# Relational graph convolution with masked multi-head attention and a feed-forward layer

A Trainium2 kernel in raw Bass, and a series of changes to it. Each change is traced through the code, then its result is given.

The kernel pads 625 nodes to 640, in five tiles of 128, and counts 10000 edges into `adjT` over 20 windows of 32 nodes. For each window the tensor engine multiplies one-hot rows into bank 0 or 1, and the scalar engine's `store_window` copies the counts out and raises `s_adj`; `all_groups`, when some window has more than six chunks, goes over all windows again, and it ends by raising `s_whole`. The scalar, vector and tensor engines then follow one `schedule`, whose ring units rotate through banks 5, 6 and 7: `s_unit` says that a bank is filled and `s_ufree` that it may be reused. The relation products accumulate in banks 0 to 4 with operands split into high and low parts. Layer normalisation, masked attention with a row maximum and the feed-forward step follow, and only rows below 625 are stored.

## The inputs

The reference program's inputs, by name, type and shape:

~~~text
x: float32 [625, 512]
src: int32 [10000]
dst: int32 [10000]
edge_type_3: int32 [10000]
node_type_3: int32 [625]
L0_gnn_W_rel: float32 [3, 512, 512]
L0_gnn_b_rel: float32 [3, 512]
L0_gnn_W_self: float32 [3, 512, 512]
L0_gnn_b_self: float32 [3, 512]
L1_gnn_W_qkv: float32 [1536, 512]
L1_gnn_b_qkv: float32 [1536]
L1_gnn_W_ff: float32 [512, 512]
L1_gnn_b_ff: float32 [512]
~~~

## The kernel

This version passes the check below. Parts that the changes do not touch are left out, as marked.

~~~python
from contextlib import ExitStack
import concourse.bass as bass
from concourse import mybir
F32 = mybir.dt.float32
F32R = mybir.dt.float32r
F16 = mybir.dt.float16
F8 = mybir.dt.float8e4
U32 = mybir.dt.uint32
I32 = mybir.dt.int32
ALU = mybir.AluOpType
ACT = mybir.ActivationFunctionType
AX = mybir.AxisListType
P = 128
BIG = 1.0e30
EPS = 1e-5
EXACT16 = 2048
def gnn_kernel(nc, x_d, src_d, dst_d, etype_d, ntype_d, wrel_d, brel_d, wself_d, bself_d,
               wqkv_d, bqkv_d, wff_d, bff_d, out_d):
    N, D = x_d.shape
    E = src_d.shape[0]
    R = wrel_d.shape[0]
    T = wself_d.shape[0]
    DK = 64
    H = D // DK
    KD = D // P
    NT = -(-N // P)
    NP = NT * P
    LAST = N - (NT - 1) * P
    EVEN = LAST // 16 * 16
    EL = 125
    EC = E // EL
    WIN = 32
    NW = NP // WIN
    G, F = 6, 1
    PIPE_FROM, PIPE_OVER = 8, 11
    HALF = NP // 2
    NK = N + N % 2
    KEY_COLS = (HALF, NK - HALF)
    SORTED = NT + T - 1
    SP = SORTED * P
    KEYS = NT * R * WIN
    SCALE = float(DK) ** -0.5
    BG = 32
    BROWS = 2 * BG + R + T
    NS, NPR = 3, 6
    assert (N, D, E, R, T) == (625, 512, 10000, 3, 3) and EC * EL == E
    with ExitStack() as ctx:
        def sb(name, shape, dt):
            return ctx.enter_context(nc.sbuf_tensor(name, shape, dt))
        def sem(name):
            return ctx.enter_context(nc.semaphore(name))
# ... lines 52 to 89 left out
        Z_BYTES = 2 * KD * NP * 4
        W_BYTES = 2 * KD * D * 4
        RAW_BYTES = KD * D * 4
        ctx.enter_context(nc.sbuf_tensor("arena", [P, 167936 // 4], F32))
        arena0 = nc.sbuf_base - 167936
        def place(name, offset, shape, dt):
            return nc.alloc_sbuf_tensor_at(name, shape, dt, offset=arena0 + offset)
# ... lines 97 to 116 left out
        picked = place("picked", o_r4 + 55808, [P, 2, NW * G], F32)
        picked_row = place("picked_row", o_r4 + 61504, [P, NW * G], F16)
        pick = place("pick", o_r4 + 56768, [EC, NW, G], F32)
        pick_iota = place("pick_iota", o_r4 + 57248, [EC, NW, G], F32)
        tiles_i = place("tiles_i", o_r4 + 57728, [EC, 2, EL], I32)
        mcount = place("mcount", o_r4 + 39040, [P, 2, 512], F32)
        rel_sum = place("rel_sum", o_r4 + 47360, [P, NT, NP], F16)
        src_sum = place("src_sum", o_r4 + 53760, [P, R, NP], F16)
        edges_f = place("edges_f", o_r4 + 58752, [EC, 3, EL], F32)
        below = place("below", o_r4 + 60256, [P, P], F32)
        ones = place("ones", o_r4 + 60768, [P, P], F32)
        bounds = place("bounds", o_r4 + 64000, [1, 3, 32], I32)
        bounds_f = place("bounds_f", o_r4 + 64384, [1, 4, 32], F32)
        tile_iota = place("tile_iota", o_r4 + 61280, [P, 8], F32)
# ... lines 131 to 151 left out
        sorted_d = nc.dram_tensor("sorted_rows", [SP, D], F32, kind="Internal").ap()
        self_d = nc.dram_tensor("self_rows", [SP, D], F32, kind="Internal").ap()
        norm_hl = place("norm_hl", o_r4 + 35328, [P, 2, H, DK], F32R)
        banks = ctx.enter_context(nc.psum_tensor("banks", [P, 8, 512], F32))
# ... lines 156 to 196 left out
        s_unit = sem("s_unit")
        s_uhi = sem("s_uhi")
        s_ufree = sem("s_ufree")
        s_gemm = sem("s_gemm")
        s_acc = sem("s_acc")
        s_mc = sem("s_mc")
        s_rsum = sem("s_rsum")
        s_ssum = sem("s_ssum")
        s_ln = sem("s_ln")
        s_h16lo = sem("s_h16lo")
        s_mask = sem("s_mask")
        s_qk = sem("s_qk")
        s_qhi = sem("s_qhi")
        s_kcp = sem("s_kcp")
# ... lines 211 to 225 left out
        s_ff = sem("s_ff")
        s_xb = sem("s_xb")
        s_fin = sem("s_fin")
        s_out = [sem("s_out0"), sem("s_out1")]
        def z_units(r):
            return [("z", r, dt, half) for dt in range(KD) for half in range(2)]
        schedule = z_units(0) + z_units(1)
        for it in range(NT):
            schedule += [("gemm", 0, it), ("m", it, 0), ("m", it, 1)]
        schedule += [("cnt", 0, 0), ("cnt", 1, 0)] + z_units(2)
        wt_units = [("wt", g, kt) for g in range(3) for kt in range(KD)]
        for it in range(NT):
            schedule += [("gemm", 1, it)] + wt_units[3 * it:3 * it + 3]
        schedule += [("wt", 3, 0), ("wt", 3, 1)]
        for it in range(NT):
            schedule += [("gemm", 2, it), ("sum", it)]
            if it >= 2:
                schedule.append(("h2T", it - 2, 0))
            schedule.append(("ln", it))
# ... lines 245 to 251 left out
        def bank(u):
            return banks[:, 5 + number[u] % 3, :]
# ... lines 254 to 259 left out
        def pipe_bank(u):
            return banks[:, 2 + pipe_no[u] % 3, :]
        act_units = [u for u in ring if u[0] in ("z", "wt", "h2T", "q", "k")]
        act_done = {u: n + 1 for n, u in enumerate(act_units)}
        m_units = [u for u in ring if u[0] == "m"]
        def m_cols(part):
            return (0, 4 * P) if part == 0 else (4 * P, P)
        TURN, PV, RB, FF, FF_STEP = 3.2, 2.8, 10.8, 2.2, 0.3
# ... lines 268 to 288 left out
        KCOPY = [(a, hh) for a in range(KD) for hh in range(2)]
        KCOPY_DVE = [(a, 1) for a in range(KD - 2, KD)]
        KCOPY_POOL = [c for c in KCOPY if c not in KCOPY_DVE]
        def pv_place(it, a):
            return banks[:, 4, a * P:(a + 1) * P] if it < NT - 1 else banks[:, a, 0:P]
        def split_count(n):
            return 4 * min(n, KD) + 2 * max(n - KD, 0)
        WINDOW_CHUNKS, PICK, PICKED, BOUNDS, EDGE_KEYS, MASKS, BIASES = 3, 6, 7, 10, 11, 14, 16
        BIASES_IN = 9 * 16
        FILLS = 25
        RSUMS, SSUMS = NT * (R - 1), R * (NT - 1)
        b_raw = ybuf[0:BROWS, 0, :]
        block = ctx.enter_context(nc.Block())
        @block.sync
        def _(sp):
            sp.dma_start(edges_i[:, 1, :], dst_d.rearrange("(c p) -> c p", p=EL)).then_inc(s_dst, 16)
            sp.dma_start(edges_i[:, 0, :], src_d.rearrange("(c p) -> c p", p=EL)).then_inc(s_edges, 16)
# ... lines 306 to 308 left out
            sp.dma_start(xs[0:EVEN, NT - 1, :], x_d[(NT - 1) * P:(NT - 1) * P + EVEN, :]).then_inc(s_x, 16)
            sp.dma_start(xs[EVEN:LAST, NT - 1, :], x_d[(NT - 1) * P + EVEN:N, :]).then_inc(s_x, 16)
            sp.wait_ge(s_x, 48)
            def self_weights(t):
                sp.dma_start(w_self[:, t * KD * D:(t + 1) * KD * D].rearrange("p (k n) -> p k n", k=KD),
                             wself_d[t].rearrange("(k p) n -> p k n", p=P)).then_inc(s_wself[t], 16)
            self_weights(0)
            sp.wait_ge(s_scat, 16 * NT)
            for half, (t0, t1) in enumerate(((0, 2), (2, SORTED))):
                sp.dma_start(hs[:, t0:t1, :], sorted_d[t0 * P:t1 * P, :].rearrange("(t p) d -> p t d", p=P)
                             ).then_inc(s_hs[half], 16)
            self_weights(1)
            self_weights(2)
            for q in range(R + 4):
# ... lines 323 to 328 left out
                elif q >= 2:
                    sp.wait_ge(s_unit, number[("wt", q - 2 - R, KD - 1)] + 1)
                if q < R:
                    w = wrel_d[q].rearrange("(k p) n -> p k n", p=P)
# ... lines 333 to 337 left out
            for it in range(NT):
                rows = P if it < NT - 1 else EVEN
                sp.wait_ge(s_fin, it + 1)
                sp.dma_start(out_d[it * P:it * P + rows, :], ybuf[0:rows, it % 2, :]).then_inc(s_out[it % 2], 16)
            it = NT - 1
            sp.dma_start(out_d[it * P + EVEN:N, :], ybuf[EVEN:LAST, it % 2, :]).then_inc(s_out[it % 2], 16)
            sp.wait_ge(s_out[0], 16 * (-(-NT // 2) + 1))
            sp.wait_ge(s_out[1], 16 * (NT // 2))
        @block.gpsimd
        def _(pool):
            nc.gpsimd.memset(ntype_i[:], 0).then_inc(s_fill, 1)
            nc.gpsimd.memset(xs[:, NT - 1, :], 0.0).then_inc(s_fill, 1)
            nc.gpsimd.memset(ident[:], 0.0).then_inc(s_fill, 1)
            pool.wait_ge(s_fill, 3)
            nc.gpsimd.affine_select(out=ident[:], in_=ident[:], compare_op=ALU.not_equal, fill=1.0, base=0,
# ... lines 353 to 365 left out
            pool.wait_ge(s_fill, 4)
            nc.gpsimd.tensor_copy(ident16[:], ident[:]).then_inc(s_fill, 1)
            nc.gpsimd.tensor_copy(ident_r[:], ident[:]).then_inc(s_ident, 1)
            nc.gpsimd.memset(zero_rows[:], 0.0).then_inc(s_fill, 1)
            nc.gpsimd.memset(ones[:], 1.0).then_inc(s_fill, 1)
# ... lines 371 to 376 left out
            nc.gpsimd.memset(full[:, 0:1], -1.0).then_inc(s_fill, 1)
            nc.gpsimd.affine_select(out=below[:], in_=ones[:], compare_op=ALU.is_gt, fill=0.0, base=0,
                                    pattern=[[1, P]], channel_multiplier=-1).then_inc(s_fill, 1)
            nc.gpsimd.memset(sel6[:], 0.0).then_inc(s_fill, 1)
            nc.gpsimd.memset(mask6[:], 0.0).then_inc(s_fill, 1)
            nc.gpsimd.memset(eps_c[:], EPS).then_inc(s_fill, 1)
            pool.wait_ge(s_fill, 20)
            for r in range(R):
                nc.gpsimd.memset(sel6[:, r, r:BROWS:BG], 1.0).then_inc(s_fill, 1)
            def weights_lo(q, kt):
                pool.wait_ge(s_whi, q + 1)
                nc.gpsimd.tensor_tensor(w_hl[q % 2][:, 1, kt], raw[q % 2][:, kt],
                                        w_hl[q % 2][:, 0, kt].bitcast(F32), ALU.subtract).then_inc(s_wlo, 1)
            pool.wait_ge(s_place, 1)
            pool.wait_ge(s_zero, 16)
# ... lines 392 to 408 left out
            for n, u in enumerate(m_units):
                _, it, part = u
                c0, cn = m_cols(part)
                pool.wait_ge(s_ln, n + 1)
                pool.wait_ge(s_ufree, number[u] + 1)
                nc.gpsimd.tensor_tensor(mask_add[:, it, c0:c0 + cn], mask_add[:, it, c0:c0 + cn],
                                        mlog[:, n % 2, 0:cn], ALU.subtract).then_inc(s_mask, 1)
            for kt in range(KD):
                weights_lo(2, kt)
            for it in range(NT):
                pool.wait_ge(s_bias, BIASES_IN)
                pool.wait_ge(s_y, it + 1)
                nc.gpsimd.tensor_tensor(xs[:, it, :], xs[:, it, :], bff_rows[:], ALU.add).then_inc(s_xb, 1)
            pool.wait_ge(s_xb, NT)
            for n, (a, hh) in enumerate(KCOPY_POOL):
# ... lines 424 to 427 left out
                nc.gpsimd.tensor_copy(k_lo[other:other + 64, 2 * a + hh, 0:NK],
                                      k_lo[me:me + 64, 2 * a + hh, 0:NK].bitcast(F32)).then_inc(s_kcl, 1)
            pool.wait_ge(s_kcl, len(KCOPY_POOL))
            for n in range(NT * KD):
                it, a = divmod(n, KD)
# ... lines 433 to 436 left out
        def _(act):
# ... lines 438 to 448 left out
            def weights_hi(q):
                act.wait_ge(s_raw[q % 2], 16 * (q // 2 + 1))
                if q < 2:
                    act.wait_ge(s_pipe, len(pipe))
                else:
                    act.wait_ge(s_gemm, q - 1)
                nc.scalar.activation(w_hl[q % 2][:, 0], raw[q % 2][:], ACT.Copy).then_inc(s_whi, 1)
            def standard_deviation(layer, t0, t1, count):
                act.wait_ge(s_var, count)
                nc.scalar.activation(rstd[:, layer, t0:t1, 0], mv[:, layer, t0:t1, 1], ACT.Sqrt,
                                     bias=eps_c[:]).then_inc(s_std, 1)
            def store_window(w):
                act.wait_ge(s_slot, G * (w + 1))
                nc.scalar.activation(adjT[:, :, :, w * WIN:(w + 1) * WIN],
                                     banks[:, w % 2, 0:NT * R * WIN].rearrange("p (t r i) -> p t r i", t=NT, r=R),
                                     ACT.Copy).then_inc(s_adj, 1)
            act.wait_ge(s_fill, FILLS)
            nc.scalar.activation(warm[:, 0:1], eps_c[:], ACT.Sqrt)
# ... lines 467 to 472 left out
            def rows0(it):
                nc.scalar.activation(in0[:, it, :], xs[:, it, :], ACT.Relu, bias=shift[:, 0, it:it + 1],
                                     scale=rstd[:, 0, it, 1:2]).then_inc(s_y0, 1)
            def h16_hi(it):
                act.wait_ge(s_y0, it + 1)
                nc.scalar.activation(h16[:, 0, it, :], in0[:, it, :], ACT.Copy).then_inc(s_h16hi, 1)
            for it in range(NT):
                rows0(it)
            act.dma_start(bv_rows[:], bqkv_d[2 * D:3 * D].partition_broadcast(P)).then_inc(s_bias, 16)
            act.dma_start(bff_rows[:], bff_d.partition_broadcast(P)).then_inc(s_bias, 16)
            def unit_part(u):
                kind = u[0]
                if kind not in ("z", "wt", "h2T", "q", "k"):
                    return
                act.wait_ge(s_unit, number[u] + 1)
                if kind == "h2T":
                    it = u[1]
# ... lines 490 to 499 left out
                elif kind == "wt":
                    _, g, kt = u
                    if u == ("wt", 0, 0):
                        act.wait_ge(s_mask, len(m_units))
                    to = wqkvT[:, 0, kt, g * D:(g + 1) * D] if g < 3 else wffT[:, 0, kt, :]
                    ins = nc.scalar.activation(to, bank(u), ACT.Copy)
                else:
                    _, a, half = u
                    n = a if kind == "k" else KD + a
                    cn = KEY_COLS[half] if kind == "k" else HALF
                    if n == 0:
                        act.wait_ge(s_keys, BIASES)
                    if n >= 2:
                        act.wait_ge(s_qk, split_count(n - 1))
                    ins = nc.scalar.activation(qk_f[:, n % 2, half * HALF:half * HALF + cn], bank(u)[:, 0:cn],
                                               ACT.Identity, bias=bqk[:, n:n + 1],
                                               scale=-SCALE if kind == "q" else 1.0)
                ins.then_inc(s_uhi, 1)
            def pipe_copy(u):
                kind, t = u
                act.wait_ge(s_pipe, pipe_no[u] + 1)
                if kind == "turn":
                    to = hsT[:, t % 4]
                    if t >= 4:
                        act.wait_ge(s_pipe, pipe_no[("self", t - 4)] + 1)
                    ins = nc.scalar.activation(to, pipe_bank(u).rearrange("p (k i) -> p k i", k=KD), ACT.Copy)
                else:
                    ins = nc.scalar.activation(hs[:, t, :], pipe_bank(u), ACT.Copy)
                ins.then_inc(s_pcopy, 1)
            for w in range(NW):
# ... lines 530 to 533 left out
                if w == 4:
                    act.wait_ge(s_bias, BIASES_IN)
                    nc.scalar.activation(bhl[:], b_raw, ACT.Copy).then_inc(s_bhi, 1)
                if 9 <= w < 9 + NT:
                    h16_hi(w - 9)
            weights_hi(0)
            n_ln = 0
            for u in schedule:
# ... lines 542 to 552 left out
                if u[0] == "ln":
# ... lines 554 to 556 left out
                    if it >= 2:
                        act.wait_ge(s_unit, number[("h2T", it - 2, 0)] + 1)
                    nc.scalar.activation(ybuf[:, it % 2, :], xs[:, it, :], ACT.Identity, bias=shift[:, 1, it:it + 1],
                                         scale=rstd[:, 1, it, 1:2]).then_inc(s_y, 1)
# ... lines 561 to 611 left out
        def _(dve):
            links = [0]
            def chain(ins):
                links[0] += 1
                ins.then_inc(s_chain, 1)
                dve.wait_ge(s_chain, links[0])
# ... lines 618 to 628 left out
            def statistics(layer, it):
                chain(nc.vector.bn_stats(stats[:, it, :], xs[:, it, :]))
                return nc.vector.bn_aggr(mv[:, layer, it, :], stats[:, it, :])
# ... lines 632 to 657 left out
            def window_bounds():
                dve.wait_ge(s_prep, 4)
                brow = banks[0:1, 3, 0:2 * NW]
                chain(nc.vector.tensor_copy(bounds_f[:, 0:2, 0:NW], brow.rearrange("p (b w) -> p b w", b=2)))
                chain(nc.vector.scalar_tensor_tensor(out=bounds_f[:, 2, 0:NW], in0=bounds_f[:, 0, 0:NW], scalar=1.0,
                                                     in1=bounds_f[:, 1, 0:NW], op0=ALU.add, op1=ALU.max))
                chain(nc.vector.tensor_tensor(bounds_f[:, 3, 0:NW], bounds_f[:, 2, 0:NW], bounds_f[:, 0, 0:NW],
                                              ALU.subtract))
                chain(nc.vector.tensor_reduce(bounds_f[:, 3, NW:NW + 1], bounds_f[:, 3, 0:NW], AX.X, ALU.max))
                nc.vector.tensor_copy(bounds[:, 2, 0:NW + 1], bounds_f[:, 3, 0:NW + 1]).then_inc(s_keys, 1)
                nc.vector.tensor_copy(bounds[:, 0, 0:NW], bounds_f[:, 0, 0:NW]).then_inc(s_keys, 1)
                nc.vector.tensor_copy(bounds[:, 1, 0:NW], bounds_f[:, 2, 0:NW]).then_inc(s_keys, 1)
            def chunk_keys():
                nc.vector.tensor_copy(edge_keys[0:EL, :, 0:EC], banks[0:EL, 2, 192:192 + 2 * EC]
                                      .rearrange("p (k c) -> p k c", k=2)).then_inc(s_keys, 1)
            def node_types():
                dve.wait_ge(s_nodes, 32)
                nc.vector.tensor_copy(ntype_f[:], ntype_i[:]).then_inc(s_type, 1)
            def type_masks():
                dve.wait_ge(s_prep, 5)
                for t in range(T):
                    nc.vector.tensor_scalar(type_mask[:, :, t], banks[:, 4, 400:400 + NT], float(t), None,
                                            ALU.is_equal).then_inc(s_type, 1)
# ... lines 681 to 693 left out
            def tile_types():
                chain(nc.vector.tensor_scalar(tile_off[:, 0, :], tile_iota[0:1, :], type_base[0:1, 1:2], None,
                                              ALU.is_ge))
                chain(nc.vector.scalar_tensor_tensor(out=tile_off[:, 1, :], in0=tile_iota[0:1, :],
                                                     scalar=type_base[0:1, 2:3], in1=tile_off[:, 0, :],
                                                     op0=ALU.is_ge, op1=ALU.add))
                nc.vector.tensor_scalar(tile_off_i[:], tile_off[:, 1, :], float(KD * D), None, ALU.mult
                                        ).then_inc(s_place, 1)
            def masks():
                dve.wait_ge(s_fill, FILLS)
                dve.wait_ge(s_type, 1 + T)
                for g in range(3):
                    nc.vector.tensor_copy(mask6[:, :, g * BG + R:g * BG + R + T], type_mask[:]
                                          ).then_inc(s_keys, 1)
            def biases():
                dve.wait_ge(s_prep, 7)
                nc.vector.tensor_copy(bqk[:, 0:KD], banks[:, 5, KD:2 * KD]).then_inc(s_keys, 1)
                nc.vector.tensor_scalar(bqk[:, KD:2 * KD], banks[:, 5, 0:KD], -SCALE, None, ALU.mult
                                        ).then_inc(s_keys, 1)
            def factors(layer, t0, t1):
                chain(nc.vector.reciprocal(rstd[:, layer, t0:t1, 1], rstd[:, layer, t0:t1, 0]))
                nc.vector.scalar_tensor_tensor(out=shift[:, layer, t0:t1], in0=mv[:, layer, t0:t1, 0], scalar=-1.0,
                                               in1=rstd[:, layer, t0:t1, 1], op0=ALU.mult, op1=ALU.mult
                                               ).then_inc(s_factor, 1)
            def one_hots(to_row, to_key, row, key, w):
                nc.vector.tensor_scalar(to_row, iota[:, 0:P], -1.0, row, ALU.add, ALU.is_equal)
                return key_one_hot(to_key, key, w)
            def key_one_hot(to_key, key, w):
                return nc.vector.tensor_scalar(to_key, iota[:], float(KEYS * w), key, ALU.add, ALU.is_equal)
            def hot_group(w):
                par = w % 2
                if w >= 2:
                    dve.wait_ge(s_slot, G * (w - 1))
                nc.vector.tensor_tensor(row_hot[:, par], iota[:, 0:P].unsqueeze(1).broadcast_to([P, G, P]),
                                        picked_row[:, w * G:(w + 1) * G].unsqueeze(2).broadcast_to([P, G, P]),
                                        ALU.is_equal)
                for k in range(G):
                    n = w * G + k
                    key_one_hot(key_hot[:, par, k, :], picked[:, 1, n:n + 1], w).then_inc(s_hot, 1)
            def all_groups():
                with dve.If(widest > G):
                    dve.wait_ge(s_adj, NW)
                    for w in range(NW):
                        lo = dve.value_load(bounds[0:1, 0, w:w + 1], min_val=0, max_val=EC)
                        hi = dve.value_load(bounds[0:1, 1, w:w + 1], min_val=1, max_val=EC)
                        with dve.Fori(lo, hi, F) as c:
                            dve.wait_ge(s_taken, dve.snap(asked, min_val=1, max_val=1 << 20))
                            dve.reg_add(asked, asked, F)
                            for k in range(F):
                                one_hots(further_row[:, k, :], further_key[:, k, :],
                                         edge_keys[:, 0, bass.ds(c + k, 1)], edge_keys[:, 1, bass.ds(c + k, 1)], w
                                         ).then_inc(s_further, 1)
                        dve.wait_ge(s_again, w + 1)
                        counts = banks[:, w % 2, 0:KEYS].rearrange("p (t r i) -> p t r i", t=NT, r=R)
                        nc.vector.tensor_copy(adjT[:, :, :, w * WIN:(w + 1) * WIN], counts).then_inc(s_copied, 1)
                        dve.wait_ge(s_copied, w + 1)
                        nc.vector.tensor_tensor(
                            adjT_res[:, :, :, w * WIN:(w + 1) * WIN], counts, adjT[:, :, :, w * WIN:(w + 1) * WIN],
                            ALU.subtract, saturate=False).then_inc(s_stored, 1)
                nc.vector.engine_nop().then_inc(s_whole, 1)
            def unit_part(u):
# ... lines 755 to 783 left out
                elif kind == "m":
# ... lines 785 to 791 left out
                    nc.vector.tensor_scalar(mask_add[:, it, c0:c0 + cn], b[:, 0:cn], 0.0, BIG,
                                            ALU.is_equal, ALU.mult).then_inc(s_ufree, 1)
                elif kind == "v":
                    jt = u[1]
                    dve.wait_ge(s_bias, BIASES_IN)
                    nc.vector.tensor_tensor(v_sb[:, jt, :], b, bv_rows[:], ALU.add).then_inc(s_ufree, 1)
                elif kind == "q":
                    nc.vector.engine_nop().then_inc(s_ufree, 1)
                    if u[2] == 1 and u[1] < KD - 1:
                        split_q(u[1])
                else:
                    nc.vector.engine_nop().then_inc(s_ufree, 1)
                    if u[2] == 1:
                        split_k(u[1])
            def split_q(a):
                f = qk_f[:, (KD + a) % 2, :]
                for hh in range(2):
                    me, other = 64 * hh, 64 - 64 * hh
                    dve.wait_ge(s_qhi, 2 * a + hh + 1)
                    nc.vector.tensor_tensor(q_st[other:other + 64, 2 * a + hh, :], f[me:me + 64],
                                            q_st[me:me + 64, 2 * a + hh, :].bitcast(F32), ALU.subtract
                                            ).then_inc(s_qk, 1)
            def split_k(a):
                f = qk_f[:, a % 2, 0:NK]
                for hh in range(2):
                    me = 64 * hh
                    nc.vector.tensor_copy(k_hi[me:me + 64, 2 * a + hh, 0:NK], f[me:me + 64]).then_inc(s_qk, 1)
                for hh in range(2):
                    me = 64 * hh
# ... lines 821 to 824 left out
                    if (a, hh) in KCOPY_DVE:
                        other = 64 - 64 * hh
                        dve.wait_ge(s_qk, 4 * a + hh + 3)
                        nc.vector.tensor_copy(k_lo[other:other + 64, 2 * a + hh, 0:NK],
                                              k_lo[me:me + 64, 2 * a + hh, 0:NK].bitcast(F32)).then_inc(s_kcd, 1)
            dve.wait_ge(s_keys, PICKED)
            dve.wait_ge(s_fill, 11)
# ... lines 832 to 852 left out
            for w in range(NW):
# ... lines 854 to 861 left out
                    biases()
                if w == 10:
                    dve.wait_ge(s_bhi, 1)
                    nc.vector.tensor_tensor(bhl[BG:BG + R + T, :], b_raw[BG:BG + R + T, :],
                                            bhl[BG:BG + R + T, :].bitcast(F32), ALU.subtract).then_inc(s_blo, 1)
            all_groups()
            def relation_sum(n):
                jt, step = divmod(n, R - 1)
                if step:
                    dve.wait_ge(s_rsum, n)
                nc.vector.tensor_tensor(rel_sum[:, jt, :], adjT[:, jt, 0, :] if step == 0 else rel_sum[:, jt, :],
                                        adjT[:, jt, step + 1, :], ALU.add).then_inc(s_rsum, 1)
            def source_sum(n):
                r, step = divmod(n, NT - 1)
                if step:
                    dve.wait_ge(s_ssum, n)
                nc.vector.tensor_tensor(src_sum[:, r, :], adjT[:, 0, r, :] if step == 0 else src_sum[:, r, :],
                                        adjT[:, step + 1, r, :], ALU.add).then_inc(s_ssum, 1)
            def sums_beside(u):
                n = z_units(0).index(u) if u[1] == 0 else KD * 2 + z_units(1).index(u)
                if n == 0:
                    dve.wait_ge(s_slot, G * NW)
                    dve.wait_ge(s_adj, NW)
                if n < RSUMS // 2:
                    relation_sum(2 * n)
                    relation_sum(2 * n + 1)
                elif n - RSUMS // 2 < SSUMS:
                    source_sum(n - RSUMS // 2)
                if n == 4 * KD - 1:
                    for m in range(n - RSUMS // 2 + 1, SSUMS):
                        source_sum(m)
            for u in schedule:
                if u[0] == "z" and u[1] < 2:
                    sums_beside(u)
                if u[0] == "sum":
                    it = u[1]
                    dve.wait_ge(s_self, 16 * NT)
                    dve.wait_ge(s_acc, it + 1)
                    chain(nc.vector.tensor_tensor(self_sum[:, it, :], banks[:, it, :], self_sum[:, it, :],
                                                  ALU.add))
# ... lines 902 to 963 left out
        def _(pe):
            mm = nc.tensor.matmul
            PASSES = ((0, 0), (0, 1), (1, 0))
# ... lines 967 to 973 left out
            mm(banks[0:EC, 3, 64:64 + NW], win_c[:, 2:3].broadcast_to([NW, EC]), ident[0:NW, 0:NW], start=True,
               stop=True, skip_group_check=True).then_inc(s_prep, 1)
            pe.wait_ge(s_keys, PICK)
            for k in range(2):
# ... lines 978 to 988 left out
            pe.wait_ge(s_keys, PICKED)
            nc.tensor.transpose(banks[:, 4, 400:400 + NT], ntype_f[:], ident[0:NT, 0:NT]).then_inc(s_prep, 1)
            pe.sem_inc(s_taken, F)
            filled = pe.alloc_register(name="filled_pe")
            pe.reg_mov(filled, F)
            def first_chunks(w):
                if w >= 2:
                    pe.wait_ge(s_adj, w - 1)
                for k in range(G):
                    pe.wait_ge(s_hot, w * G + k + 1)
                    mm(banks[:, w % 2, 0:KEYS], row_hot[:, w % 2, k, :], key_hot[:, w % 2, k, :],
                       start=(k == 0), stop=True, skip_group_check=True).then_inc(s_slot, 1)
            first_chunks(0)
            pe.wait_ge(s_type, 1 + T)
            pe.wait_ge(s_fill, FILLS)
            mm(banks[:, 4, 420:420 + NT * T], below[:], type_mask[:].rearrange("p n t -> p (n t)"), start=True,
               stop=True, skip_group_check=True)
            for it in range(NT):
                ins = mm(banks[:, 4, 420 + (it + 1) * T:420 + (NT + 1) * T].rearrange("p (n t) -> p n t", t=T), ones[:],
                         type_mask[:, it:it + 1, :].broadcast_to([P, NT - it, T]),
                         start=False, stop=True, skip_group_check=True)
            ins.then_inc(s_prep, 1)
            def all_chunks():
                with pe.If(widest > G):
                    pe.wait_ge(s_adj, NW)
                    for w in range(NW):
                        count = pe.value_load(bounds[0:1, 2, w:w + 1], min_val=1, max_val=EC)
# ... lines 1016 to 1019 left out
                        with pe.Fori(0, count, F):
                            pe.wait_ge(s_further, pe.snap(filled, min_val=1, max_val=1 << 20))
                            pe.reg_add(filled, filled, F)
                            for k in range(F):
                                mm(banks[:, w % 2, 0:KEYS], further_row[:, k, :], further_key[:, k, :],
                                   start=False, stop=True, skip_group_check=True).then_inc(s_taken, 1)
                        mm(banks[:, w % 2, 500:501], ident16[:], ident16[:, 0:1], start=False, stop=True,
                           skip_group_check=True).then_inc(s_again, 1)
            def pipe_unit(u):
                kind, t = u
# ... lines 1030 to 1032 left out
                if kind == "turn":
                    pe.wait_ge(s_hs[0 if t < 2 else 1], 16)
                    for kt in range(KD):
                        ins = nc.tensor.transpose(pipe_bank(u)[:, kt * P:(kt + 1) * P], hs[:, t, kt * P:(kt + 1) * P],
# ... lines 1037 to 1040 left out
                    for kt in range(KD):
                        ins = mm(pipe_bank(u), hsT[:, t % 4, kt, :], w_self[:, bass.ds(offsets[t] + kt * D, D)],
                                 start=(kt == 0), stop=(kt == KD - 1))
                ins.then_inc(s_pipe, 1)
            def take_bank(u):
                if number[u] == 0:
                    pe.wait_ge(s_adj, NW)
                    pe.wait_ge(s_whole, 1)
                    pe.wait_ge(s_keys, BIASES)
                if number[u] >= 3:
                    pe.wait_ge(s_ufree, number[u] - 2)
            def unit(u):
                kind = u[0]
                take_bank(u)
# ... lines 1055 to 1059 left out
                    for kt in range(KD):
                        ins = nc.tensor.transpose(b[:, kt * P:(kt + 1) * P], rows[:, kt * P:(kt + 1) * P], ident[:])
                elif kind == "cnt":
                    half = u[1]
                    cols = slice(half * HALF, (half + 1) * HALF)
                    if half == 0:
                        pe.wait_ge(s_ssum, SSUMS)
                        pe.wait_ge(s_keys, MASKS)
                        pe.wait_ge(s_fill, FILLS)
                    for it in range(NT):
                        a, z = max(it * P, half * HALF), min((it + 1) * P, (half + 1) * HALF)
                        if a < z:
                            mm(b[0:BROWS, a - half * HALF:z - half * HALF], mask6[:, it, :],
                               ident16[:, a - it * P:z - it * P], start=(a == half * HALF), stop=False,
                               skip_group_check=True)
                    with pe.If(widest > EXACT16 // EL):
                        for r in range(R):
                            for jt in range(NT):
                                for part in (adjT_res, adjT):
                                    ins = mm(b[0:BROWS, 0:HALF], sel6[:, r, :], part[:, jt, r, cols], start=False,
                                             stop=(part is adjT and r == R - 1 and jt == NT - 1),
                                             skip_group_check=True)
                        ins.then_inc(s_unit, 1)
                    with pe.Else():
                        for r in range(R):
                            ins = mm(b[0:BROWS, 0:HALF], sel6[:, r, :], src_sum[:, r, cols], start=False,
                                     stop=(r == R - 1), skip_group_check=True)
                        ins.then_inc(s_unit, 1)
                    return
                elif kind == "z":
                    _, r, dt, half = u
                    cols = slice(half * HALF, (half + 1) * HALF)
                    if (r, dt, half) == (0, 0, 0):
                        pe.wait_ge(s_h16lo, NT)
                    feats = slice(dt * P, (dt + 1) * P)
                    pairs = [(p, jt) for jt in range(NT) for p in range(2)]
                    def add(adj, pick, start, stop):
                        for n, (p, jt) in enumerate(pick):
                            ins = mm(b[:, 0:HALF], h16[:, p, jt, feats], adj[:, jt, r, cols],
                                     start=(start and n == 0), stop=(stop and n == len(pick) - 1),
                                     skip_group_check=True)
                        return ins
                    add(adjT, pairs[:-1], True, False)
                    with pe.If(widest > EXACT16 // EL):
                        add(adjT_res, pairs, False, False)
                    ins = add(adjT, pairs[-1:], False, True)
                elif kind == "m":
                    _, it, part = u
                    tiles = range(4) if part == 0 else range(4, NT)
                    items = [(r, jt) for jt in tiles for r in range(R)]
                    if u == m_units[0]:
                        pe.wait_ge(s_rsum, RSUMS)
                    with pe.If(widest > EXACT16 // EL):
                        for adj in (adjT, adjT_res):
                            for n, (r, jt) in enumerate(items):
                                rows = (jt - tiles[0]) * P
                                ins = mm(b[:, rows:rows + P], adj[:, jt, r, it * P:(it + 1) * P], ident16[:],
                                         start=(adj is adjT and n == 0),
                                         stop=(adj is adjT_res and n == len(items) - 1), skip_group_check=True)
                        ins.then_inc(s_unit, 1)
                    with pe.Else():
                        for jt in tiles:
                            rows = (jt - tiles[0]) * P
                            ins = mm(b[:, rows:rows + P], rel_sum[:, jt, it * P:(it + 1) * P], ident16[:],
                                     start=(jt == tiles[0]), stop=(jt == tiles[-1]), skip_group_check=True)
                        ins.then_inc(s_unit, 1)
                    return
                elif kind == "wt":
                    _, g, kt = u
                    q = R + g
                    pe.wait_ge(s_raw[q % 2], 16 * (q // 2 + 1))
                    for o in range(4):
                        ins = nc.tensor.transpose(b[:, o * P:(o + 1) * P], raw[q % 2][:, o, kt * P:(kt + 1) * P],
                                                  ident[:])
                elif kind in ("q", "k"):
                    _, a, half = u
                    o = (0 if kind == "q" else D) + a * P
                    cn = KEY_COLS[half] if kind == "k" else HALF
                    if u == ("k", 0, 0):
                        pe.wait_ge(s_ufree, number[("h2T", NT - 1, 0)] + 1)
                    n = 0
                    for kt in range(KD):
                        for pw, ph in PASSES:
                            ins = mm(b[:, 0:cn], wqkvT[:, pw, kt, o:o + P],
# ... lines 1144 to 1146 left out
                else:
                    pe.wait_ge(s_ufree, number[("h2T", u[1], 0)] + 1)
                    ins = gemm(b, h2T, u[1], wqkvT, 2 * D, D)
                ins.then_inc(s_unit, 1)
            def gemm(to, lhs, it, weights, c0, cn, start=True):
                n = 0
                for kt in range(KD):
                    for pl, pw in PASSES:
                        ins = mm(to, lhs[:, pl, kt, it * P:(it + 1) * P], weights[:, pw, kt, c0:c0 + cn],
                                 start=(start and n == 0), stop=(n == 3 * KD - 1), skip_group_check=True)
                        n += 1
                return ins
# ... lines 1159 to 1175 left out
            for u in schedule:
# ... lines 1177 to 1179 left out
                    unit(u)
                    continue
                _, r, it = u
                if it == 0:
                    pe.wait_ge(s_wlo, KD * (r + 1))
                    pe.wait_ge(s_ufree, number[("z", r, KD - 1, 1)] + 1)
                if r == 1:
                    if it == 0:
                        pe.wait_ge(s_blo, 1)
                        pe.wait_ge(s_ufree, number[("cnt", 1, 0)] + 1)
                    mm(banks[:, it, :], cnt6[:, it * P:(it + 1) * P], bhl[:], start=False, stop=False,
                       skip_group_check=True)
                ins = gemm(banks[:, it, :], zT[r % 2], it, w_hl[r % 2], 0, D, start=(r == 0))
                if r == R - 1:
                    ins.then_inc(s_acc, 1)
                elif it == NT - 1:
                    ins.then_inc(s_gemm, 1)
            for step in attention:
                kind, n = step
                if kind == "score":
# ... lines 1200 to 1203 left out
                    if n == 0:
                        pe.wait_ge(s_kcp, 2 * KD)
                        pe.wait_ge(s_kcl, len(KCOPY_POOL))
                        pe.wait_ge(s_kcd, len(KCOPY_DVE))
                    if n >= 2:
                        pe.wait_ge(s_smax, n - 1)
# ... lines 1210 to 1215 left out
                elif kind == "turn":
                    pe.wait_ge(s_exp, (4 * n + 3) // NT + 1)
                    if n == 0:
                        pe.wait_ge(s_ufree, len(ring))
                    if n >= 2:
                        pe.wait_ge(s_pta if n % 2 == 0 else s_ptd, n // 2)
                    for i in range(4):
                        h, jt = divmod(4 * n + i, NT)
                        ins = nc.tensor.transpose(banks[:, 5 + n % 2, i * P:(i + 1) * P],
                                                  p_sb[:, h % NPR, jt * P:(jt + 1) * P], ident[:])
                    ins.then_inc(s_tr, 1)
                elif kind == "pv":
                    it, a = divmod(n, KD)
                    f = ((2 * n + 2) * NT - 1) // 4
                    pe.wait_ge(s_pta, (f + 2) // 2)
                    pe.wait_ge(s_ptd, (f + 1) // 2)
                    if a == 0 and it == NT - 1:
                        pe.wait_ge(s_smax, NT * H)
                    elif a == 0 and it >= 1:
                        pe.wait_ge(s_msg, KD * it)
                    for jt in range(NT):
                        for hh in range(2):
                            s = ((2 * n + hh) * NT + jt) % (NT * H)
                            h = 2 * a + hh
                            ins = mm(pv_place(it, a)[64 * hh:64 * hh + 64],
                                     v_sb[:, jt, h * DK:(h + 1) * DK], pT[:, s, :],
                                     start=(jt == 0), stop=(jt == NT - 1), skip_group_check=True)
                    ins.then_inc(s_pv, 1)
                elif kind == "rb":
                    pe.wait_ge(s_norm, n + 1)
                    if n >= 1:
                        pe.wait_ge(s_fin, n)
# ... lines 1248 to 1266 left out
def load_bounds(eng, nc, bounds, row, nw, last):
    _, values = nc.values_load_multi_w_load_instructions(
        bounds[0:1, row, 0:nw], engines=(eng.engine,), min_val=0, max_val=last,
        skip_runtime_bounds_check_because="the vector engine clamped them")
    return values
INPUTS = ["x", "src", "dst", "edge_type_3", "node_type_3", "L0_gnn_W_rel", "L0_gnn_b_rel", "L0_gnn_W_self",
          "L0_gnn_b_self", "L1_gnn_W_qkv", "L1_gnn_b_qkv", "L1_gnn_W_ff", "L1_gnn_b_ff"]
def kernel(**inputs):
# ... lines 1275 to 1279 left out
    for name in INPUTS:
        a = np.ascontiguousarray(inputs[name])
        arrays[f"in_{name}_dram"] = a
        args.append(nc.dram_tensor(f"in_{name}_dram", a.shape, mybir.dt.from_np(a.dtype), kind="ExternalInput").ap())
    shape = inputs["x"].shape
    args.append(nc.dram_tensor("out_0_dram", shape, F32, kind="ExternalOutput").ap())
# ... lines 1286 to 1289 left out
~~~

## The check

Each version is built for the chip and then run in the instruction-level simulator with its race detector on. The run must end, and the outputs must be finite and agree with the reference within bounds. A version can fail by a data race (a PSUM bank conflict among them), a semaphore race, a deadlock, NaN or inf, wrong values, a read of memory that it has not written, or a refusal by the build. The simulator fills memory that was never written with NaN and refuses most reads of bytes that still belong to an earlier tile.

## Change 1, to the kernel above

~~~diff
--- before.py
+++ after.py
@@ -1075,17 +1075,12 @@
                     with pe.If(widest > EXACT16 // EL):
                         for r in range(R):
                             for jt in range(NT):
-                                for part in (adjT_res, adjT):
-                                    ins = mm(b[0:BROWS, 0:HALF], sel6[:, r, :], part[:, jt, r, cols], start=False,
-                                             stop=(part is adjT and r == R - 1 and jt == NT - 1),
-                                             skip_group_check=True)
-                        ins.then_inc(s_unit, 1)
-                    with pe.Else():
-                        for r in range(R):
-                            ins = mm(b[0:BROWS, 0:HALF], sel6[:, r, :], src_sum[:, r, cols], start=False,
-                                     stop=(r == R - 1), skip_group_check=True)
-                        ins.then_inc(s_unit, 1)
-                    return
+                                mm(b[0:BROWS, 0:HALF], sel6[:, r, :], adjT_res[:, jt, r, cols], start=False,
+                                   stop=False, skip_group_check=True)
+                    for r in range(R):
+                        for jt in range(NT):
+                            ins = mm(b[0:BROWS, 0:HALF], sel6[:, r, :], adjT[:, jt, r, cols], start=False,
+                                     stop=(r == R - 1 and jt == NT - 1), skip_group_check=True)
                 elif kind == "z":
                     _, r, dt, half = u
                     cols = slice(half * HALF, (half + 1) * HALF)
~~~

The `cnt` units now add `adjT` tile by tile on every run, with `adjT_res` added first when `widest > EXACT16 // EL`, in place of the branch that read `src_sum`, and they no longer return early. Two things are to be checked: whether each `cnt` unit increments `s_unit` exactly once on either path, and whether all writes of `adjT` and `adjT_res` are ordered before these matmuls.

In `unit` the last loop over `r` and `jt` of the `cnt` branch stands outside `pe.If`, so `ins` is its matmul with r = 2 and jt = 4 on either path. Control then falls to the `ins.then_inc(s_unit, 1)` that closes `unit`. The conditional loop issues 15 residual matmuls and increments nothing. Each `cnt` unit thus adds one to `s_unit` whichever way the test against 16 goes. The mask matmuls have already opened all 320 columns with a single start, so both orders of adding give one sum.

`adjT` is written by 20 `store_window` activations, each raising `s_adj`, and by `all_groups`, which also writes `adjT_res`. The `s_whole` increment sits on an engine instruction behind those writes in a queue that the Trainium skill's PSUM page calls strict FIFO.

Ring unit 0 is `("z", 0, 0, 0)`. There `take_bank` waits for `s_adj` at 20 and `s_whole` at 1, and the `cnt` units follow in the same tensor-engine program. Every write of both tensors is ordered first.

Verdict: it passes the check.

Result: the version passed the check.

## Change 2, to the kernel above

~~~diff
--- before.py
+++ after.py
@@ -1001,6 +1001,8 @@
             first_chunks(0)
             pe.wait_ge(s_type, 1 + T)
             pe.wait_ge(s_fill, FILLS)
+            for b in (5, 6, 7):
+                mm(banks[:, b, NK - HALF:HALF], ident16[:], ident16[:, 0:NP - NK], start=True, stop=True)
             mm(banks[:, 4, 420:420 + NT * T], below[:], type_mask[:].rearrange("p n t -> p (n t)"), start=True,
                stop=True, skip_group_check=True)
             for it in range(NT):
@@ -1088,14 +1090,15 @@
                     return
                 elif kind == "z":
                     _, r, dt, half = u
-                    cols = slice(half * HALF, (half + 1) * HALF)
+                    cn = KEY_COLS[half]
+                    cols = slice(half * HALF, half * HALF + cn)
                     if (r, dt, half) == (0, 0, 0):
                         pe.wait_ge(s_h16lo, NT)
                     feats = slice(dt * P, (dt + 1) * P)
                     pairs = [(p, jt) for jt in range(NT) for p in range(2)]
                     def add(adj, pick, start, stop):
                         for n, (p, jt) in enumerate(pick):
-                            ins = mm(b[:, 0:HALF], h16[:, p, jt, feats], adj[:, jt, r, cols],
+                            ins = mm(b[:, 0:cn], h16[:, p, jt, feats], adj[:, jt, r, cols],
                                      start=(start and n == 0), stop=(stop and n == len(pick) - 1),
                                      skip_group_check=True)
                         return ins
@@ -1134,7 +1137,7 @@
                 elif kind in ("q", "k"):
                     _, a, half = u
                     o = (0 if kind == "q" else D) + a * P
-                    cn = KEY_COLS[half] if kind == "k" else HALF
+                    cn = KEY_COLS[half]
                     if u == ("k", 0, 0):
                         pe.wait_ge(s_ufree, number[("h2T", NT - 1, 0)] + 1)
                     n = 0
~~~

Three matmuls write columns `NK - HALF:HALF` of banks 5, 6 and 7 early, and the second-half `z` and `q` units then compute only `KEY_COLS[half]` columns. Two things are to be checked: whether no other engine or open accumulation uses those banks when the three matmuls run, and whether the bank columns that `z` and `q` units skip hold finite data that cannot alter valid nodes.

The three matmuls stand behind `pe.wait_ge(s_fill, FILLS)`, so `ident16` is complete. Ahead of them `first_chunks(0)` has used bank 0, and the node-type transpose bank 4. `type_masks` waits for `s_prep` at 5 for that transpose, and the group right after the new matmuls adds the sixth; `biases` reads bank 5 only at 7. The ring begins when `take_bank` sees `s_adj` at 20, and only window 0 has been issued here. Banks 5, 6 and 7 are idle.

`KEY_COLS[1]` is 306, so the skipped columns are 306 to 319. The early product puts zeros and ones there. The first short unit, `("z", 0, 0, 1)`, is number 1 in bank 6 and finds exactly those; a start clears bits and keeps unwritten bytes (the Trainium skill, PSUM). Later short units find these values or earlier finite ring results.

The columns are nodes 626 to 639. In `gemm` each node is one output row, so what they hold stays in padding rows. As keys such nodes have edge count 0, which the `m` units turn into `BIG`, and the stores end at `N` = 625.

Verdict: it passes the check.

Result: the version passed the check.

## Change 3, on top of change 1

~~~diff
--- before.py
+++ after.py
@@ -1001,6 +1001,8 @@
             first_chunks(0)
             pe.wait_ge(s_type, 1 + T)
             pe.wait_ge(s_fill, FILLS)
+            for b in (5, 6, 7):
+                mm(banks[:, b, NK - HALF:HALF], ident16[:], ident16[:, 0:NP - NK], start=True, stop=True)
             mm(banks[:, 4, 420:420 + NT * T], below[:], type_mask[:].rearrange("p n t -> p (n t)"), start=True,
                stop=True, skip_group_check=True)
             for it in range(NT):
@@ -1129,7 +1131,7 @@
                 elif kind in ("q", "k"):
                     _, a, half = u
                     o = (0 if kind == "q" else D) + a * P
-                    cn = KEY_COLS[half] if kind == "k" else HALF
+                    cn = KEY_COLS[half]
                     if u == ("k", 0, 0):
                         pe.wait_ge(s_ufree, number[("h2T", NT - 1, 0)] + 1)
                     n = 0
@@ -1216,8 +1218,9 @@
                         pe.wait_ge(s_pta if n % 2 == 0 else s_ptd, n // 2)
                     for i in range(4):
                         h, jt = divmod(4 * n + i, NT)
-                        ins = nc.tensor.transpose(banks[:, 5 + n % 2, i * P:(i + 1) * P],
-                                                  p_sb[:, h % NPR, jt * P:(jt + 1) * P], ident[:])
+                        rows = P if h < (NT - 1) * H else LAST
+                        ins = nc.tensor.transpose(banks[:, 5 + n % 2, i * P:i * P + rows],
+                                                  p_sb[0:rows, h % NPR, jt * P:(jt + 1) * P], ident[0:rows, 0:rows])
                     ins.then_inc(s_tr, 1)
                 elif kind == "pv":
                     it, a = divmod(n, KD)
@@ -1232,8 +1235,9 @@
                         for hh in range(2):
                             s = ((2 * n + hh) * NT + jt) % (NT * H)
                             h = 2 * a + hh
-                            ins = mm(pv_place(it, a)[64 * hh:64 * hh + 64],
-                                     v_sb[:, jt, h * DK:(h + 1) * DK], pT[:, s, :],
+                            rows = P if it < NT - 1 else LAST
+                            ins = mm(pv_place(it, a)[64 * hh:64 * hh + 64, 0:rows],
+                                     v_sb[:, jt, h * DK:(h + 1) * DK], pT[:, s, 0:rows],
                                      start=(jt == 0), stop=(jt == NT - 1), skip_group_check=True)
                     ins.then_inc(s_pv, 1)
                 elif kind == "rb":
~~~

Banks 5, 6 and 7 get an early write, `q` units compute `KEY_COLS[half]` columns, and the last tile's transposes and `pv` matmuls cover only `LAST` rows. Two things are to be checked: whether columns `LAST:P` of the transpose banks and `pv_place` hold written, finite data wherever they are still read, and whether the `q` activation finds finite data in bank columns `NK - HALF:HALF`.

A `turn` step covers blocks 4n to 4n + 3 with h = block // 5, so h reaches 32 at block 160, step 40. Steps 0 to 39 write all 512 columns, bank 5 for even n and bank 6 for odd n. Columns 113 to 127 of each block therefore hold earlier transposed probabilities, which are finite. The tile-4 `pv` matmuls read `pT[:, s, 0:rows]` with 113 columns and never take them in.

For tile 4 `pv_place` is `banks[:, a, 0:P]` with a from 0 to 3. Those banks were written across 512 columns by the relation `gemm` calls, and a start clears bits without touching unwritten bytes. Columns 113 to 127 are queries 625 to 639, and the last store takes `ybuf[EVEN:LAST, ...]`, below row 113.

For `q`, half 1 writes 306 columns and the activation reads 320. Eight `z` units per relation write `b[:, 0:HALF]`, visiting banks 5, 6 and 7, and the `wt` transposes later fill all 512 columns. Both leave finite data in columns 306 to 319, and these become queries from 626 up. The early product meets idle banks: it runs before the sixth `s_prep` increment, `biases` reads bank 5 only at 7, and the ring waits for `s_adj` at 20.

Verdict: it passes the check.

Result: the version passed the check.

## Change 4, on top of change 3

~~~diff
--- before.py
+++ after.py
@@ -235,7 +235,7 @@
         schedule += [("cnt", 0, 0), ("cnt", 1, 0)] + z_units(2)
         wt_units = [("wt", g, kt) for g in range(3) for kt in range(KD)]
         for it in range(NT):
-            schedule += [("gemm", 1, it)] + wt_units[3 * it:3 * it + 3]
+            schedule += [("gemm", 1, it)] + wt_units[(0, 3, 6, 8, 10)[it]:(3, 6, 8, 10, 12)[it]]
         schedule += [("wt", 3, 0), ("wt", 3, 1)]
         for it in range(NT):
             schedule += [("gemm", 2, it), ("sum", it)]
~~~

The twelve `wt_units` are spread over the five `("gemm", 1, it)` steps as 3, 3, 2, 2, 2 rather than 3, 3, 3, 3, 0. Two things are to be checked: whether every `wt` unit still appears once and in an order that agrees with `number` and the `s_unit` waits, and whether the waits on `s_raw`, `s_gemm`, `s_ufree` and `s_mask` can all be met in the new order.

The slices are 0:3, 3:6, 6:8, 8:10 and 10:12. Each end is the next start, so the twelve units appear once each, in their old order. A `gemm` step uses `banks[:, it, :]` and takes no ring number. `number` therefore keeps every value, and with it the bank `5 + number[u] % 3` and the thresholds on `s_unit`. The scalar, vector and tensor engines all loop over this one `schedule`.

What moves is `("gemm", 1, 3)`, now ahead of unit 8, and `("gemm", 1, 4)`, now ahead of units 10 and 11. For relation 1 the waits on `s_wlo`, `s_ufree` and `s_blo` are taken only at it = 0, so these two steps wait for no `wt` unit.

On `s_raw`, units 8 to 11 need load q = 5, which the sync engine starts after `("wt", 0, 3)`, index 3. Group 3 needs q = 6, released by index 7. Both come earlier on the tensor engine. `weights_hi(2)` asks `s_gemm` for 1, given by `("gemm", 0, 4)`. The `s_mask` wait follows all ten `m` units, and each `s_ufree` threshold of the tensor engine names an earlier ring unit. No wait points forward.

Verdict: it passes the check.

Result: the version passed the check.

## Change 5, to the kernel above

~~~diff
--- before.py
+++ after.py
@@ -881,7 +881,6 @@
                 n = z_units(0).index(u) if u[1] == 0 else KD * 2 + z_units(1).index(u)
                 if n == 0:
                     dve.wait_ge(s_slot, G * NW)
-                    dve.wait_ge(s_adj, NW)
                 if n < RSUMS // 2:
                     relation_sum(2 * n)
                     relation_sum(2 * n + 1)
~~~

The vector engine's wait for `s_adj` to reach `NW` before the first sum in `sums_beside` is removed, and its wait on `s_slot` stays. Two things are to be checked: whether `relation_sum` and `source_sum` read `adjT` only after every `store_window` write has finished, and whether all readers of the buffers that `rel_sum` and `src_sum` overlay are done before the sums are written.

`store_window(w)` waits for `s_slot` at G * (w + 1), writes 32 columns of every row of `adjT`, and raises `s_adj` when done. `s_slot` is raised by the tensor engine, so 120 is the very event that lets the scalar engine begin window 19. In `first_chunks` the tensor engine waits for `s_adj` at w - 1, which is 18 before window 19. A vector-engine wait for `s_slot` at 120 therefore vouches for stores 0 to 17 only. The `dve.wait_ge(s_adj, NW)` in `all_groups` lies inside `dve.If(widest > G)` and is skipped when no window exceeds six chunks.

`relation_sum(0)` then reads `adjT[:, jt, 0, :]` and `adjT[:, jt, step + 1, :]` over all 640 columns. Columns 576 to 607 belong to window 18, released at `s_slot` 114 and not known to be finished. The read races with that activation, and with window 19's as well.

The overlay of `picked` is in order: `src_sum` covers it, its readers feed `s_hot`, and the tensor engine consumes all 120 hot pairs before `s_slot` reaches 120. The unordered read of `adjT` remains.

Verdict: it fails with a data race.

Result: the version failed with a data race.

~~~text
RaceCondition: Single-core race (core 0)
READ(adjT_60) without proper synchronization with prior op WRITE(adjT_60) which is Activation instruction #59, but this READ is only synchronized with Activation instructions through #57.
Prior Instruction I-476 : ACT Activation wait:S[s_slot]>=114 out=[dt.float16@adjT_60_set+576:[[9600, 128], [640, 15], [1, 32]]] in=[dt.float32@banks_set:[[4096, 128], [1, 480]], 0, 1, 0] func=ActivationFunctionType.Copy  update:S[s_adj]++1
Current Instruction I-2136 : DVE TensorTensor wait:S[s_slot]>=120 out=[dt.float16@rel_sum_73_set:[[3200, 128], [1, 640]]] in=[dt.float16@adjT_60_set:[[9600, 128], [1, 640]], dt.float16@adjT_60_set+640:[[9600, 128], [1, 640]]] op=AluOpType.add  update:S[s_rsum]++1
~~~
